# A change to a kernel

A Trainium2 kernel in raw Bass. Each change is traced through the code before it is run; then its result is given, and at the end why.

## The inputs

The reference program's inputs, by name, type and shape:

~~~text
x: float32 [4, 512, 512]
ctx_1024: float32 [4, 512, 256]
mask_BxS2_bf1: bool [4, 512]
L0_attn_Wq_w: float32 [512, 512]
L0_attn_Wq_b: float32 [512]
L0_attn_Wk_w: float32 [32, 512]
L0_attn_Wk_b: float32 [32]
L0_attn_Wv_w: float32 [32, 512]
L0_attn_Wv_b: float32 [32]
L0_xattn_Wq: float32 [128, 256]
L0_xattn_bq: float32 [128]
L0_xattn_Wk: float32 [128, 256]
L0_xattn_bk: float32 [128]
L0_ffn_gate_up_packed: int32 [2816, 64]
L0_ffn_gate_up_scales: float16 [4, 2816]
L0_ffn_down_packed: int32 [512, 176]
L0_ffn_down_scales: float16 [11, 512]
L1_attn_Wqkv_w: float32 [1536, 512]
L1_attn_Wqkv_b: float32 [1536]
L1_attn_out_w: float32 [512, 512]
L1_attn_out_b: float32 [512]
L1_xattn_Wq: float32 [512, 2048]
L1_xattn_Wk: float32 [256, 1024]
L1_xattn_Wv: float32 [256, 1024]
L1_xattn_Wo: float32 [2048, 512]
L1_ffn_Wr: float32 [32, 512]
L1_ffn_U: float32 [32, 512, 16]
L1_ffn_V: float32 [32, 16, 512]
L1_ffn_attr: float32 [32, 32]
L1_ffn_Wa: float32 [1, 32]
~~~

## The kernel

This version passes the check below. Parts that the changes do not touch are left out, as marked.

~~~python
from contextlib import ExitStack
import concourse.bass as bass
from concourse import mybir
P = 128
F32 = mybir.dt.float32
F32R = mybir.dt.float32r
BF16 = mybir.dt.bfloat16
F16 = mybir.dt.float16
I32 = mybir.dt.int32
U32 = mybir.dt.uint32
U8 = mybir.dt.uint8
ALU = mybir.AluOpType
ACT = mybir.ActivationFunctionType
AX = mybir.AxisListType
B, S, D = 4, 512, 512
QT = S // P
T = B * QT
KC = D // P
TOK = B * S
NH, HD = 16, 32
C = 256
CC = C // P
class State:
# ... lines 24 to 37 left out
    def sems(self, *names):
        return [self.sem(n) for n in names]
def tensors(nc, stack):
    def sb(name, shape, dt):
        return stack.enter_context(nc.sbuf_tensor(name, shape, dt))
    def ps(name, shape, dt=F32):
        return stack.enter_context(nc.psum_tensor(name, shape, dt))
# ... lines 45 to 49 left out
    st.x_in = x_in
def layer0_attention(st, *args):
    st.l0_args = args
class Preparation:
    def __init__(self, st, loads, jobs, fills):
        self.st, self.loads, self.jobs, self.fills, self.banks = st, loads, jobs, fills, []
        self.loaded, self.filled, self.turned, self.hi_done, self.lo_done = st.sems(
            "w_loaded", "w_filled", "w_turned", "w_hi", "w_lo")
# ... lines 58 to 65 left out
    def turn(self, pe, j):
        sources, hi, lo = self.jobs[j]
        bank = self.banks[j % len(self.banks)]
# ... lines 69 to 72 left out
        at = 0
        for s in sources:
            rows, cols = s.shape
# ... lines 76 to 120 left out
def norm_to_features(st, name, loads=(), jobs=(), fills=()):
    nc = st.nc
    R = 4
    var_ready, std_ready, chain, xn_ready, turned, hi_done, bank_free = st.sems(
        "var_ready", "std_ready", "norm_chain", "xn_ready", "x_turned", "xT_hi_done", "x_bank_free")
    prep = Preparation(st, loads, jobs, fills)
    with ExitStack() as stack:
        sb, ps = tensors(nc, stack)
# ... lines 129 to 131 left out
        bank = [ps(f"{name}_bank{s}", [P, KC, P]) for s in range(R)]
        prep.banks = [ps(f"{name}_w_bank{s}", [P, 512]) for s in range(R)] if jobs else []
        with nc.Block() as block:
# ... lines 135 to 163 left out
            def _(act):
# ... lines 165 to 168 left out
                for t in range(T):
                    act.wait_ge(turned, t + 1)
                    act.activation(st.xT_hi[:, :, t * P:(t + 1) * P], bank[t % R][:], ACT.Copy).then_inc(hi_done, 1)
            @block.tensor
            def _(pe):
                for j in range(len(jobs)):
                    prep.turn(pe, j)
                for t in range(T):
# ... lines 177 to 181 left out
                    last.then_inc(turned, 1)
def project(st, name, wT_hi, wT_lo, bias, kinds, q_dram, k_dram, v, vh):
# ... lines 184 to 189 left out
    rows = vh * HD
    V_LAG = min(NV, 2)
    projected, hi_done, lo_done, vT_ready, v_turned, v_read = st.sems(
        "projected", "hi_done", "lo_done", "vT_ready", "v_turned", "v_read")
    stored = st.sems("stored_0", "stored_1")
    with ExitStack() as stack:
        sb, ps = tensors(nc, stack)
# ... lines 197 to 199 left out
        bank = [ps(f"{name}_bank{s}", [P, S]) for s in range(2)]
        v_bank = ps(f"{name}_v_bank", [P, QT, P])
        with nc.Block() as block:
            @block.tensor
            def _(pe):
                pe.sem_inc(v_turned, 2)
                with pe.Fori(0, B) as b:
                    def turn_v(n):
                        pe.wait_ge(vT_ready, b * NV + n + 3)
                        pe.wait_ge(v_read, b * NV + n + 1)
# ... lines 210 to 245 left out
            def _(dve):
                dve.sem_inc(lo_done, NQK)
                dve.sem_inc(v_read, 1)
                with dve.Fori(0, B) as b:
                    for f in range(NT):
                        if f >= NQK:
# ... lines 252 to 256 left out
                            last.then_inc(v_read, 1)
# ... lines 258 to 276 left out
class PairAttention:
    R = 6
    def __init__(self, st, stack, name, q_dram, k_dram, v, per_head, out, written_out=0):
        self.written_out = written_out
        self.st, self.q_dram, self.k_dram, self.v, self.per_head, self.out = st, q_dram, k_dram, v, per_head, out
# ... lines 282 to 284 left out
        self.maxed, self.max_read, self.ms_ready, self.mrow_turned, self.mrow_ready, self.scored, self.exp_done = \
            st.sems("maxed", "max_read", "ms_ready", "mrow_turned", "mrow_ready", "scored", "exp_done")
        self.weighed, self.oT_ready, self.turned, self.o_read, self.max_hi_done, self.rden_done, self.on_done = \
            st.sems("weighed", "oT_ready", "turned", "o_read", "max_hi_done", "rden_done", "on_done")
        self.ks_made, self.vs_cleared, self.vs_made, self.v_staged, self.ms_cleared = \
            st.sems("ks_made", "vs_cleared", "vs_made", "v_staged", "ms_cleared")
        self.loaded = st.sems(*(f"qk_loaded_{s}" for s in range(self.R)))
        sb, ps = tensors(st.nc, stack)
# ... lines 293 to 299 left out
        self.on = sb(f"{name}_on", [P, QT, 2, HD], F32)
        self.vs = [sb(f"{name}_vs{s}", [P, QT, 2, self.W], F32) for s in range(2)]
        self.oT = sb(f"{name}_oT", [P, S], F32)
# ... lines 303 to 307 left out
    def rounds(self, eng, body):
        R, NP = self.R, self.NP
# ... lines 310 to 321 left out
    def load(self, sp, p, s):
        b, h = p // (NH // 2), p % (NH // 2)
        cols, rows = bass.ds(b * S, S), bass.ds(h * self.W, self.W)
# ... lines 325 to 327 left out
        for dst, part, src in ((self.qs[s], 0, q_src[0]), (self.ks[s], 2, k_src[0])):
            sp.dma_start(dst[part * HD:part * HD + HD].bitcast(F32), src).then_inc(self.loaded[s], 16)
        for n in range(2):
            sp.dma_start(self.qs[s][(n + 1) * HD:(n + 2) * HD].bitcast(F32), q_src[n]).then_inc(self.loaded[s], 16)
            sp.dma_start(self.ks[s][n * HD:(n + 1) * HD].bitcast(F32), k_src[n]).then_inc(self.loaded[s], 16)
# ... lines 333 to 344 left out
    def maximum(self, pe, p, s, j):
        n, q = j // QT, j % QT
        if j == 0:
            pe.wait_ge(self.loaded[s], 96 // self.R * (p - s) + 96)
# ... lines 349 to 376 left out
    def turn(self, pe, p):
# ... lines 378 to 383 left out
        last.then_inc(self.turned, 1)
    def tensor(self, pe, beside=None):
        R = self.R
# ... lines 387 to 421 left out
    def stage_values(self, pool):
        def stage(p, s):
            b, h = p // (NH // 2), p % (NH // 2) * 2
            reached(pool, self.weighed, p - 1)
            for n in range(2):
                values = self.v[:, bass.ds(b * QT, QT), bass.ds(h + n, 1) if self.per_head else slice(0, 1), :]
# ... lines 428 to 434 left out
    def rows(self, act, p, s):
# ... lines 436 to 439 left out
    def take_oT(self, act, p):
        act.wait_ge(self.weighed, p + 1)
        reached(act, self.turned, p)
        act.activation(self.oT[:], self.o_bank[:], ACT.Copy).then_inc(self.oT_ready, 1)
# ... lines 444 to 478 left out
    def invert(self, dve, p):
        dve.wait_ge(self.turned, p + 1)
        dve.reciprocal(self.rden[:], self.o4[:, :, :, HD:HD + 1]).then_inc(self.rden_done, 1)
    def normalise(self, dve, p):
# ... lines 483 to 485 left out
        dve.tensor_tensor(self.on[:] if self.add else self.dest(p), self.o4[:, :, :, 0:HD],
                          self.rden[:].to_broadcast([P, QT, 2, HD]), ALU.mult).then_inc(self.o_read, 1)
    def add_out(self, dve, p):
        if self.add:
            dve.wait_ge(self.o_read, p + 1)
            dve.tensor_tensor(self.dest(p), self.dest(p), self.on[:], ALU.add).then_inc(self.on_done, 1)
# ... lines 492 to 514 left out
def attend(st, name, q_dram, k_dram, v, per_head, out):
    nc = st.nc
    with ExitStack() as stack:
        att = PairAttention(st, stack, name, q_dram, k_dram, v, per_head, out)
        with nc.Block() as block:
# ... lines 520 to 524 left out
            def _(pe):
# ... lines 526 to 528 left out
                pe.wait_ge(att.ks_made, 1)
# ... lines 530 to 548 left out
    sb, _ = tensors(st.nc, st.ctx)
    st.x = sb("x_res", [P, T, D], F32)
    st.ident = sb("ident", [P, P], F32)
    st.ident_r = sb("ident_r", [P, P], F32R)
def features(st, stack, name):
    st.xT_hi = sb_tensor(st.nc, stack, f"{name}_xT_hi", [P, KC, TOK], F32R)
    st.xT_lo = sb_tensor(st.nc, stack, f"{name}_xT_lo", [P, KC, TOK], F32R)
def column(v):
    return v.rearrange("(p a) -> p a", a=1)
class Ring:
    def __init__(self, st, name, banks, jobs):
        self.st, self.banks, self.jobs = st, banks, jobs
        self.turned, self.hi_done, self.lo_done = st.sems(f"{name}_turned", f"{name}_hi_done", f"{name}_lo_done")
    def turn(self, pe, j):
        sources, hi, lo = self.jobs[j]
        bank = self.banks[j % len(self.banks)]
        reached(pe, self.lo_done, j - len(self.banks) + 1)
        at = 0
        for s in sources:
            rows, cols = s.shape
            last = pe.transpose(bank[0:cols, at:at + rows], s, self.st.ident[0:rows, 0:rows])
            at += rows
        last.then_inc(self.turned, 1)
# ... lines 572 to 575 left out
    def take_hi(self, act, j):
        act.wait_ge(self.turned, j + 1)
# ... lines 578 to 582 left out
    def take_both(self, dve, j):
        dve.wait_ge(self.turned, j + 1)
        dve.tensor_copy(self.jobs[j][1], self.view(j)).then_inc(self.hi_done, 1)
        self.take_lo(dve, j)
class Norm:
    def __init__(self, st, stack, name, xn):
        sb, _ = tensors(st.nc, stack)
        self.st, self.name = st, name
# ... lines 591 to 594 left out
    def begin(self, xn):
        self.xn, self.links, self.groups = xn, 0, {}
        self.chain, self.var_ready, self.std_ready, self.xn_ready = self.st.sems(
# ... lines 598 to 602 left out
    def stats(self, dve, g, tiles):
        for t in range(tiles.start, tiles.stop):
            self.tile_stats(dve, t)
        self.combine(dve, g, tiles)
# ... lines 607 to 620 left out
    def root(self, act, g, tiles):
        act.wait_ge(self.var_ready, g + 1)
        act.activation(self.mv[:, 2, tiles], self.mv[:, 1, tiles], ACT.Sqrt).then_inc(self.std_ready, 1)
    def scales(self, dve, g, known=None):
# ... lines 625 to 631 left out
                          ALU.mult, ALU.add).then_inc(self.xn_ready, 1)
class PackedWeights:
    MAG, SIGN, BASE = 7 << 22, 1 << 31, 124 << 23
    def __init__(self, st, stack, I):
        sb, _ = tensors(st.nc, stack)
# ... lines 637 to 672 stand in the diff
            shift = at - 4 * j
            op = ALU.logical_shift_left if shift >= 0 else ALU.logical_shift_right
            gu_words = self.packed[:].rearrange("p (n c) w -> p c n w", n=2)[:, bass.ds(c, 1), :, :]\
                .rearrange("p a n w -> p (a n) w")
            dn_words = self.dpacked[:, :, bass.ds(c * (P // 8), P // 8)]
# ... lines 678 to 684 left out
    def column_scales(self, dve, c):
        return dve.tensor_copy(self.csc[:, :, 0:2 * KC].rearrange("p r (n k) -> p r n k", n=2),
                               self.scale[:, :, bass.ds(c, 1), 0:2, :].rearrange("p r a n k -> p r (a n) k"))
    def values(self, dve):
        g = self.mag[:].bitcast(F32)
        return dve.scalar_tensor_tensor(self.w32[:], g, 0.25, g, ALU.min, ALU.add)
# ... lines 691 to 693 left out
    def scale_weights(self, act, pieces=range(9)):
        w32, csc = self.w32, self.csc
        for i in pieces:
            part = w32[:, 2, :] if i == 8 else w32[:, i // KC, i % KC * P:(i % KC + 1) * P]
            last = act.activation(part, part, ACT.Identity, bias=csc[:, 1, i:i + 1], scale=csc[:, 0, i:i + 1])
        return last
def batch_tiles(b):
    return slice(b * QT, (b + 1) * QT)
def project_and_attend(st, Wq_w, Wq_b, Wk_w, Wk_b, Wv_w, Wv_b):
    nc, x_in = st.nc, st.x_in
    NF = KC + 1
    q_dram = nc.dram_tensor("l0_q", (2, D, TOK), F32).ap()
    k_dram = nc.dram_tensor("l0_k", (2, HD, TOK), F32).ap()
    NW = D + 2 * HD
    st.carried = ExitStack()
# ... lines 709 to 712 left out
        st.ffn_x = [sb_tensor(nc, under, f"ffn_xA_{part}", [P, 2, KC, S], F32R) for part in ("hi", "lo")]
    later = sb_tensor(nc, st.carried, "fa_raw", [P, 2 * KC * NW])
    with ExitStack() as under:
# ... lines 716 to 718 left out
        k_hi, k_lo = (sb_tensor(nc, under, f"l0_k_{part}", [HD, S], F32R) for part in ("hi", "lo"))
        q_hi, q_lo = ([sb_tensor(nc, under, f"l0_q_{part}{f}", [P, S], F32R) for f in range(KC)]
                      for part in ("hi", "lo"))
    room = 4 * (2 * KC * TOK + 4 * S + 2 * KC * S)
    fa_ctxT = [sb_tensor(nc, st.carried, f"fa_ctxT_{part}", [P, CC, TOK], F32R) for part in ("hi", "lo")]
    fa_wT = [sb_tensor(nc, st.carried, f"fa_wT_{part}", [P, CC, 2 * P], F32R) for part in ("hi", "lo")]
    st.fa_norm = Norm(st, st.carried, "fan", None)
    gate_up_packed, gate_up_scales, down_packed, down_scales = st.ffn_args
    pk = st.packed = PackedWeights(st, st.carried, gate_up_packed.shape[0] // 2)
    st.mix_bytes = 4 * (2 * CC * 2 * P + 13 * T)
    room -= 4 * 2 * CC * TOK + st.mix_bytes + pk.bytes
    st.fa_features = fa_ctxT, fa_wT
    st.fa_raw = (later[:, 0:T * C].rearrange("p (t c) -> p t c", t=T),
                 later[:, T * C:T * C + 2 * C].rearrange("p (n c) -> p n c", n=2))
    ctx_in, fa_Wq, fa_Wk = st.fa_inputs
    with ExitStack() as stack:
        sb, _ = tensors(nc, stack)
# ... lines 736 to 745 stand in the diff
                   st.xT_hi[:, :, t * P:(t + 1) * P], st.xT_lo[:, :, t * P:(t + 1) * P]) for t in range(T)]
        jobs = [([wkv[:, c * P:(c + 1) * P] for c in range(KC)], wT_hi[:, :, D:], wT_lo[:, :, D:])]
        for c in range(KC):
            jobs += [w_jobs[c], x_jobs[c]]
        jobs += x_jobs[KC:]
        ring = Ring(st, "l0r", att.max_bank, jobs)
# ... lines 752 to 758 left out
        fa_ring = Ring(st, "fac", att.max_bank, fa_jobs)
# ... lines 760 to 762 left out
        def last_job(b):
            return job_of(b * QT + QT - 1)
        x_loaded = st.sems(*(f"x_loaded_{b}" for b in range(B)))
        w_loaded, zeroed, made, ident_r_made = st.sems("w_loaded", "ident_zeroed", "ident_made", "ident_r_made")
# ... lines 767 to 774 stand in the diff
        with nc.Block() as block:
            @block.sync
            def _(sp):
                def load_x(b):
                    sp.dma_start(st.x[:, batch_tiles(b), :], x_in[b].rearrange("(q p) d -> p q d", p=P))\
                        .then_inc(x_loaded[b], 16)
                load_x(0)
                sp.dma_start(wkv[0:HD, :], Wk_w).then_inc(w_loaded, 16)
                sp.dma_start(wkv[HD:2 * HD, :], Wv_w).then_inc(w_loaded, 16)
                sp.dma_start(wq, Wq_w.rearrange("(f p) d -> p f d", p=P)).then_inc(w_loaded, 16)
                sp.dma_start(bias[:, 0:KC], Wq_b.rearrange("(f p) -> p f", p=P), allow_slow_non_contiguous=True)\
                    .then_inc(w_loaded, 16)
                for n, w in enumerate((Wk_b, Wv_b)):
                    sp.dma_start(bias[n * HD:(n + 1) * HD, KC:NF], column(w), allow_slow_non_contiguous=True)\
# ... lines 789 to 794 stand in the diff
                    for part, tile in enumerate((k_hi, k_lo)):
                        sp.dma_start(k_dram[part, :, cols], tile[:].bitcast(F32)).then_inc(k_stored, 16)
                    for f in range(KC):
                        sp.wait_ge(lo_done, b * KC + f + 1)
                        for part, tile in enumerate((q_hi, q_lo)):
                            sp.dma_start(q_dram[part, f * P:(f + 1) * P, cols], tile[f][:].bitcast(F32))\
                                .then_inc(q_stored[f], 16)
                    if b == 1:
# ... lines 803 to 805 left out
                        att.first_loads(sp)
# ... lines 807 to 810 left out
                pk.load(sp, gate_up_packed, down_packed, pk_loaded)
# ... lines 812 to 816 left out
                sp.wait_ge(pk_loaded, 32)
            @block.gpsimd
            def _(pool):
                pool.memset(st.ident[:], 0.0).then_inc(zeroed, 1)
                pool.wait_ge(zeroed, 1)
                pool.affine_select(out=st.ident[:], in_=st.ident[:], compare_op=ALU.not_equal, fill=1.0, base=0,
                                   pattern=[[-1, P]], channel_multiplier=1).then_inc(made, 1)
                pool.wait_ge(made, 1)
                att.make_constants(pool)
                pool.wait_ge(v_read, B)
                att.stage_values(pool)
            @block.tensor
            def _(pe):
                def turn_x(t):
                    pe.wait_ge(norm.xn_ready, t + 1)
                    ring.turn(pe, job_of(t))
                def project(b, f):
# ... lines 834 to 842 left out
                    cols = slice(D, D + 2 * HD) if f == 0 else slice((f - 1) * P, f * P)
                    m = 0
                    for c in range(KC):
                        for w, x in ((wT_hi, st.xT_hi), (wT_hi, st.xT_lo), (wT_lo, st.xT_hi)):
                            last = pe.matmul(bank[n % 3][0:cols.stop - cols.start, :], w[:, c, cols],
                                             x[:, c, b * S:(b + 1) * S], start=(m == 0), stop=(m == 3 * KC - 1))
                            m += 1
                    last.then_inc(projected, 1)
# ... lines 851 to 856 stand in the diff
                    last.then_inc(v_turned, 1)
                def maxima(p, tiles):
                    for j in tiles:
                        att.maximum(pe, p, p, j)
                pe.wait_ge(made, 1)
                pe.wait_ge(w_loaded, 16 * 6)
                ring.turn(pe, 0)
                for c in range(KC):
                    ring.turn(pe, 2 * c + 1)
                    turn_x(c)
                for b in range(B - 1):
# ... lines 868 to 870 left out
                    turn_x((b + 1) * QT)
                    project(b, 2)
                    turn_x((b + 1) * QT + 1)
# ... lines 874 to 886 left out
                pe.wait_ge(att.ks_made, 1)
                pe.wait_ge(ident_r_made, 1)
                pe.wait_ge(v_read, B)
# ... lines 890 to 894 left out
                def turn_context(n):
                    if n % 8 >= len(fa_jobs) // 2:
                        return
                    if n == 0:
                        pe.wait_ge(fa_loaded, 48)
                        pe.wait_ge(att.max_read, 8 * att.NP)
# ... lines 901 to 903 left out
            def _(act):
                def take(b, f):
# ... lines 906 to 914 left out
                    act.activation(kv32[:], src[0:2 * HD, :], ACT.Identity, bias=bias[0:2 * HD, KC:NF])
                    reached(act, k_stored, 32 * b)
                    act.activation(k_hi[:], src[0:HD, :], ACT.Identity, bias=bias[0:HD, KC:NF]).then_inc(kv_ready, 1)
                norm.root(act, 0, batch_tiles(0))
                for j in range(last_job(0) + 1):
                    ring.take_hi(act, j)
                for b in range(B - 1):
                    take(b, 0)
                    norm.root(act, b + 1, batch_tiles(b + 1))
                    for f in range(1, NF):
                        take(b, f)
                        for t in AFTER[f]:
                            ring.take_hi(act, job_of((b + 1) * QT + t))
                act.activation(att.warm[:], st.ident[:, 0:1], ACT.Exp)
                for f in range(NF - 1):
# ... lines 930 to 936 stand in the diff
                        if p == first:
                            act.wait_ge(pk_csc, 1)
                            act.wait_ge(pk_f, 1)
                            act.wait_ge(pk_consts, 2)
                        last = pk.scale_weights(act, range(3 * (p - first), 3 * (p - first) + 3))
                        if p == first + 2:
                            last.then_inc(pk_scaled, 1)
                    if p == att.NP - 1:
                        st.fa_norm.root(act, 0, batch_tiles(0))
                att.scalar(act, scale_first_weights)
            @block.vector
            def _(dve):
                def k_low(b):
                    dve.wait_ge(kv_ready, b + 1)
                    dve.tensor_tensor(k_lo[:], kv32[0:HD, :], k_hi[:].bitcast(F32), ALU.subtract)\
                        .then_inc(klo_done, 1)
                def q_low(b, f):
                    dve.wait_ge(hi_done, b * KC + f + 1)
                    dve.scalar_tensor_tensor(q_lo[f][:], bank[(b * NF + f + 1) % 3][:], bias[:, f:f + 1],
# ... lines 956 to 961 stand in the diff
                def prepare(b):
                    dve.wait_ge(x_loaded[b], 16)
                    norm.stats(dve, b, batch_tiles(b))
                def normalise(b):
                    norm.scales(dve, b)
                    for t in range(b * QT, (b + 1) * QT):
                        if b:
                            dve.wait_ge(ring.turned, job_of(t - QT) + 1)
                        norm.normalise(dve, t)
                def reduces(p, tiles):
                    for j in tiles:
                        att.reduce(dve, p, p, j)
                dve.wait_ge(made, 1)
                dve.tensor_copy(st.ident_r[:], st.ident[:]).then_inc(ident_r_made, 1)
# ... lines 976 to 1007 left out
                def unpack_first(p):
                    last = att.NP
                    if p == 2:
                        for row, value in enumerate((4.0, -1.0)):
                            dve.memset(pk.csc[:, row, 2 * KC:], value).then_inc(pk_consts, 1)
                    elif p == 3:
                        dve.wait_ge(pk_loaded, 32)
                        pk.unpack(dve, 0, 0, range(4))
                    elif p == 4:
                        pk.unpack(dve, 0, 0, range(4, 8)).then_inc(pk_mag_in, 1)
                    elif p == 5:
                        pk.unpack(dve, 0, 1, range(4))
                    elif p == last - 14:
                        pk.unpack(dve, 0, 1, range(4, 8)).then_inc(pk_sgn, 1)
# ... lines 1022 to 1029 stand in the diff
                        dve.wait_ge(pk_mag, 1)
                        pk.values(dve).then_inc(pk_f, 1)
                    elif p == last - 11:
                        dve.wait_ge(pk_f, 1)
                        pk.unpack(dve, 1, 0, range(4))
                    elif p == last - 10:
                        pk.unpack(dve, 1, 0, range(4, 8)).then_inc(pk_mag_in, 1)
                    elif p == last - 9:
                        dve.wait_ge(pk_mag_in, 2)
                        pk.exponents(dve)
                    elif p == last - 7:
                        dve.wait_ge(pk_scaled, 1)
                        dve.wait_ge(pk_sgn, 1)
                        pk.put_signs(dve).then_inc(pk_ready, 1)
                    elif p == last - 6:
                        dve.wait_ge(pk_ready, 1)
# ... lines 1046 to 1054 left out
def load_context(st, ctx_in, ctxT_hi, ctxT_lo, more_loads, more_jobs, name):
    with ExitStack() as stack:
        sb, _ = tensors(st.nc, stack)
        raw = sb(f"{name}_ctx", [P, T, C], F32)
# ... lines 1059 to 1064 left out
    st.fa_inputs = ctx_in, Wq, Wk
    st.fa_biases = bq, bk
def mix_by_context(st, bq, bk):
    nc = st.nc
    assert S == D
    with ExitStack() as stack:
        sb, ps = tensors(nc, stack)
# ... lines 1072 to 1076 left out
        norm = st.fa_norm
# ... lines 1078 to 1089 left out
        b_loaded, worked, work_read, hi_done, scored, nmax_ready, exp_done, rden_done, prob_ready = st.sems(
            "b_loaded", "worked", "work_read", "hi_done", "scored", "nmax_ready", "exp_done", "rden_done", "prob_ready")
        pk = st.packed
        pk.norm.begin([t[:] for t in pk.xn])
        mag_in, mag_ready, sgn_ready, f_ready, csc_ready, scaled = st.sems(
            "mag_in", "mag_ready", "sgn_ready", "f_ready", "csc_ready", "scaled")
        jobs, at = [], {}
# ... lines 1097 to 1117 left out
        with nc.Block() as block:
            @block.sync
            def _(sp):
                for n, vec in enumerate((bq, bk)):
                    sp.dma_start(bias[:, n:n + 1], column(vec), allow_slow_non_contiguous=True).then_inc(b_loaded, 16)
                sp.wait_ge(b_loaded, 32)
            @block.tensor
            def _(pe):
# ... lines 1126 to 1143 left out
                def turn_x(b, q):
                    pe.wait_ge(norm.xn_ready, b * QT + q + 1)
                    ring.turn(pe, at["x", b, q])
                def turn_next(q):
                    pe.wait_ge(pk.norm.xn_ready, q + 1)
# ... lines 1149 to 1152 left out
                def mix(b, t):
                    if t == 0:
                        pe.wait_ge(ring.lo_done, at["a", b, QT - 1] + 1)
# ... lines 1156 to 1175 left out
                for b in range(B):
                    more = b + 1 < B
# ... lines 1178 to 1184 left out
                    if more:
                        energies(b + 1, 0)
                    turn_attention(b, 3)
                    if more:
# ... lines 1189 to 1191 left out
                    if more:
                        energies(b + 1, 3)
                    else:
                        turn_next(0)
                        turn_next(1)
                    mix(b, 1)
                    if not more:
# ... lines 1199 to 1211 stand in the diff
                    if b == 0:
                        act.wait_ge(b_loaded, 32)
                    act.wait_ge(worked, qk_use(b, n) + 1)
                    act.activation(hi[n][:], work[n][:], ACT.Identity, bias=bias[:, n:n + 1]).then_inc(hi_done, 1)
                def exponential(b, q):
# ... lines 1217 to 1219 left out
                def normalise(b):
                    act.wait_ge(rden_done, b + 1)
                    for q in range(QT):
                        act.activation(prob[b % 2][:, q, :], prob[b % 2][:, q, :], ACT.Identity,
                                       scale=rden[:, q:q + 1]).then_inc(prob_ready, 1)
                take_qk(0, 0)
                ring.take_hi(act, at["x", 0, 0])
                take_qk(0, 1)
                ring.take_hi(act, at["x", 0, 1])
# ... lines 1229 to 1236 left out
                for b in range(B):
                    more = b + 1 < B
                    if more:
                        take_qk(b + 1, 0)
                    ring.take_hi(act, at["a", b, 0])
                    if more:
                        take_qk(b + 1, 1)
                    for k in range(1, QT):
                        ring.take_hi(act, at["a", b, k])
                    if b == 1:
                        act.wait_ge(csc_ready, 1)
                        act.wait_ge(f_ready, 1)
                        pk.scale_weights(act, range(4))
                    elif b == 2:
                        pk.scale_weights(act, range(4, 9)).then_inc(scaled, 1)
                    if more:
# ... lines 1253 to 1263 stand in the diff
            def _(dve):
                def take_qk(b, n):
                    dve.wait_ge(hi_done, 2 * b + n + 1)
                    dve.scalar_tensor_tensor(lo[n][:], work[n][:], bias[:, n:n + 1], hi[n][:].bitcast(F32),
                                             ALU.add, ALU.subtract).then_inc(work_read, 1)
# ... lines 1269 to 1277 left out
                def normalise(b):
                    norm.scales(dve, b - 1, batch_tiles(0) if b == 0 else None)
                    for q in range(QT):
                        if b:
                            dve.wait_ge(ring.turned, at["x", b - 1, q] + 1)
# ... lines 1283 to 1287 left out
                def take_down():
                    j = at["w", 2]
                    dve.wait_ge(ring.turned, j + 1)
                    dve.tensor_copy(pk.dn[:], ring.view(j)).then_inc(ring.lo_done, 1)
                    dve.sem_inc(ring.hi_done, 1)
                def normalise_next(b):
                    pk.norm.scales(dve, b)
                    for q in range(QT):
                        if b:
                            dve.wait_ge(ring.turned, at["f", q] + 1)
# ... lines 1298 to 1312 left out
                for b in range(B):
                    more = b + 1 < B
                    if more:
                        take_qk(b + 1, 0)
                    ring.take_lo(dve, at["a", b, 0])
                    if more:
                        take_qk(b + 1, 1)
                    for k in range(1, QT):
                        ring.take_lo(dve, at["a", b, k])
                        if b == 1:
                            if k == 1:
                                dve.wait_ge(f_ready, 1)
                            pk.unpack(dve, 2, 0, (2 * k - 2, 2 * k - 1))
                    if more:
                        for q in range(3):
                            maximum(b + 1, q)
                        add(b, 0)
                        maximum(b + 1, 3)
# ... lines 1331 to 1341 stand in the diff
                            ring.take_lo(dve, at["x", b + 1, q])
# ... lines 1343 to 1353 stand in the diff
                        ring.take_lo(dve, at["f", 0])
                        ring.take_lo(dve, at["f", 1])
                        add(b, 1)
                        ring.take_lo(dve, at["f", 2])
                        ring.take_lo(dve, at["f", 3])
                        normalise_next(1)
                        add(b, 2)
                        for t in range(2 * QT, 3 * QT):
                            pk.norm.tile_stats(dve, t)
# ... lines 1363 to 1365 left out
    st.ffn_args = args
# ... lines 1367 to 1369 left out
def four_bit_ffn(st):
    nc, pk = st.nc, st.packed
    NC, w32 = pk.NC, pk.w32
    with ExitStack() as stack:
        sb, ps = tensors(nc, stack)
# ... lines 1375 to 1397 left out
        mag_in, mag_ready, sgn_ready, csc_ready, f_ready, scaled, w_ready, turned, w_hi, turn_read = st.sems(
            "mag_in", "mag_ready", "sgn_ready", "csc_ready", "f_ready", "scaled", "w_ready", "turned",
            "w_hi", "turn_read")
        ysc_ready, y_turned, y_kept = st.sems("ysc_ready", "y_turned", "y_kept")
# ... lines 1402 to 1405 left out
        norm = pk.norm
        norm.begin([t[:] for t in pk.xn])
        gu_done, silu_done, h_ready, h_hi_done, h_lo_done, y_done, y_read, y_zero, sq_done, ms_ready, rms_ready = \
            st.sems("gu_done", "silu_done", "h_ready", "h_hi_done", "h_lo_done", "y_done", "y_read", "y_zero",
# ... lines 1410 to 1418 left out
        with nc.Block() as block:
# ... lines 1420 to 1423 left out
            def _(pe):
                def turn_weights(c, n):
# ... lines 1426 to 1435 left out
                    last.then_inc(turned, 1)
                def gate_up(c, s, b, n, m0, m1):
                    bank = (g_bank, u_bank)[n][b % 2]
# ... lines 1439 to 1448 left out
                def down(c, s, b, t):
# ... lines 1450 to 1460 left out
                def turn_y(t):
                    b = t // QT
                    if t % QT == 0:
                        pe.wait_ge(y_read, KC * (B * (NC - 1) + b + 1) + 2)
                        if t == 0:
                            pe.wait_ge(w_hi, 3 * NC)
# ... lines 1467 to 1472 left out
                def chunk(c, s):
                    known = isinstance(c, int)
                    more = not (known and c == NC - 1)
                    pe.wait_ge(turn_read, 2 * c + 4)
                    for b in range(B):
# ... lines 1478 to 1482 left out
                        def finished(t):
                            if b >= 2 and not more:
                                turn_y(QT * (b - 2) + t)
                            elif known and c == 0 and b < B - 1:
                                if b:
                                    pe.wait_ge(norm.xn_ready, QT * (b - 1) + t + 1)
# ... lines 1489 to 1505 left out
                pe.sem_inc(turned, 3)
# ... lines 1507 to 1520 left out
            def _(act):
# ... lines 1522 to 1524 left out
                def scale_weights(c):
                    act.wait_ge(csc_ready, c + 1)
                    act.wait_ge(f_ready, c + 1)
                    pk.scale_weights(act).then_inc(scaled, 1)
                def take_hi(c, s, n):
                    act.wait_ge(turned, 3 * c + n + 1)
# ... lines 1531 to 1541 left out
                def chunk(c, s):
                    more = not (isinstance(c, int) and c == NC - 1)
# ... lines 1544 to 1593 left out
            def _(dve):
# ... lines 1595 to 1598 left out
                for sem in (mag_ready, csc_ready, f_ready, sgn_ready, w_ready):
                    dve.sem_inc(sem, 2)
                dve.sem_inc(mag_in, 3)
                def magnitudes(c):
                    dve.wait_ge(f_ready, c)
# ... lines 1604 to 1607 left out
                def values(c):
                    dve.wait_ge(scaled, c)
                    pk.column_scales(dve, c).then_inc(csc_ready, 1)
                    dve.wait_ge(mag_ready, c + 1)
                    dve.wait_ge(turned, 3 * c)
                    pk.values(dve).then_inc(f_ready, 1)
# ... lines 1614 to 1649 left out
                def chunk(c, s):
                    known = isinstance(c, int)
                    more = not (known and c == NC - 1)
# ... lines 1653 to 1697 left out
                def normalise(b):
                    for q in range(QT):
                        if b > 1:
                            dve.wait_ge(ring.turned, QT * (b - 2) + q + 1)
# ... lines 1702 to 1733 left out
        last = eng_pe.transpose(bank[:, c * P:(c + 1) * P], source[:, c * P:(c + 1) * P], ident)
    return last
def layer1_attention(st, Wqkv_w, Wqkv_b, out_w, out_b):
    nc = st.nc
    kinds = ["q"] * KC + ["k"] * KC + ["v"] * KC
    q_dram = nc.dram_tensor("l1_q", (2, D, TOK), F32).ap()
    k_dram = nc.dram_tensor("l1_k", (2, D, TOK), F32).ap()
    with ExitStack() as outer:
        sb, _ = tensors(nc, outer)
# ... lines 1743 to 1746 left out
        with ExitStack() as stack:
# ... lines 1748 to 1752 left out
            raw = v[:].rearrange("p t h d -> p (t h d)").rearrange("p (f d) -> p f d", d=D)
# ... lines 1754 to 1766 left out
def sb_tensor(nc, stack, name, shape, dt=F32):
    return stack.enter_context(nc.sbuf_tensor(name, shape, dt))
def output_projection(st, ao, w_hi, w_lo, bias):
    nc = st.nc
    with ExitStack() as stack:
        sb, ps = tensors(nc, stack)
# ... lines 1773 to 1776 left out
        bank = [ps(f"op_bank{s}", [P, D]) for s in range(2)]
        copied, turned, hi_done, lo_done, done, read, biased = st.sems(
            "op_copied", "op_turned", "op_hi", "op_lo", "op_done", "op_read", "op_biased")
        with nc.Block() as block:
# ... lines 1781 to 1786 left out
            def _(pe):
                def turn_a(t, s):
                    pe.wait_ge(copied, t + 1)
                    pe.wait_ge(lo_done, t + 1)
                    turn_tile(pe, turn[s], a32[s], st.ident[:]).then_inc(turned, 1)
# ... lines 1792 to 1810 left out
            def _(act):
                act.sem_inc(done, 2)
                with act.Fori(0, T // 2) as j:
                    for s in range(2):
                        t = 2 * j + s
                        act.wait_ge(turned, t + 1)
# ... lines 1817 to 1819 left out
            def _(dve):
# ... lines 1821 to 1830 left out
                def add(t, s):
# ... lines 1832 to 1834 left out
                    dve.tensor_tensor(xt, bank[s][:], xt, ALU.add).then_inc(read, 1)
# ... lines 1836 to 1847 left out
def routed_mixture(st, Wr, U, V, attr, Wa, out):
    nc = st.nc
    NS, R = Wr.shape[0], U.shape[2]
# ... lines 1851 to 1854 left out
        sb, ps = tensors(nc, stack)
# ... lines 1856 to 2118 left out
def cross_attention(st, ctx_in, mask, Wq, Wk, Wv, Wo):
    nc = st.nc
    HX = 128
# ... lines 2122 to 2125 left out
    scale = HX ** -0.5
    with ExitStack() as stack:
        sb, ps = tensors(nc, stack)
# ... lines 2129 to 2134 left out
        PIECE = KC // 2 * NR * HX
        assert PIECE == 2 * CC * HX == D
        raw = [sb(f"xa_raw{n}", [P, PIECE], F32) for n in range(2)]
# ... lines 2138 to 2185 left out
        with nc.Block() as block:
            @block.sync
            def _(sp):
                def load(g):
                    for i, n in enumerate(STAGING):
# ... lines 2191 to 2197 left out
                        elif i < 3:
                            rows = slice((i - 1) * D // 2, i * D // 2)
# ... lines 2200 to 2211 left out
            def _(pool):
# ... lines 2213 to 2215 left out
                def split_weights(g):
                    loaded = ((64 * g + 32, 0), (32 * g + 16, 1), (64 * g + 48, 0), (32 * g + 32, 1), (64 * g + 64, 0))
# ... lines 2218 to 2549 left out
        st = State(nc, ctx)
# ... lines 2551 to 2575 left out
~~~

## The check

Each version is built for the chip and then run in the instruction-level simulator with its race detector on. The run must end, and the outputs must be finite and agree with the reference within bounds. A version can fail by a data race, a semaphore race, a deadlock, NaN or inf, wrong values, a read of memory that it has not written, or a refusal by the build. The simulator fills memory that was never written with NaN and refuses most reads of bytes that still belong to an earlier tile.

## Change 1, to the kernel above

~~~diff
--- before.py
+++ after.py
@@ -637,36 +637,43 @@
         self.NC = NC = I // P
         self.packed = sb("ffn_packed", [P, 2 * NC, D // 8], I32)
         self.dpacked = sb("ffn_dpacked", [P, KC, I // 8], I32)
-        raw = sb("ffn_raw_scales", [P, 160], F16)
-        self.gu_raw = raw[:, 0:2 * NC * KC].rearrange("p (k f) -> p k f", k=KC)
-        self.dn_raw = raw[:, 2 * NC * KC:3 * NC * KC].rearrange("p (c o) -> p c o", o=KC)
         self.scale = sb("ffn_scale", [P, 2, NC, 3, KC], F32)
         self.csc = sb("ffn_csc", [P, 2, 3 * KC], F32)
         self.mag = sb("ffn_mag", [P, 3, D], I32)
         self.sgn = sb("ffn_sgn", [P, 3, D], I32)
         self.w32 = sb("ffn_w32", [P, 3, D], F32)
+        self.scale_rows = 2 * NC * KC, NC * KC
         self.gu_hi = sb("ffn_gu_hi0", [P, 2, KC, P], F32R)
         self.gu_lo = sb("ffn_gu_lo0", [P, 2, KC, P], F32R)
         self.dn = sb("ffn_dn0", [P, D], F32R)
         self.xn = [sb(f"ffn_xn{q}", [P, D], F32) for q in range(QT)]
         self.norm = Norm(st, stack, "ffn", None)
-        self.bytes = 4 * (2 * NC * D // 8 + KC * I // 8 + 80 + 6 * NC * KC + 6 * KC + 9 * D + 4 * KC * P + D + QT * D
+        self.bytes = 4 * (2 * NC * D // 8 + KC * I // 8 + 6 * NC * KC + 6 * KC + 9 * D + 4 * KC * P + D + QT * D
                           + 13 * T)
     def load(self, sp, gate_up, down, loaded):
         sp.dma_start(self.packed[:], gate_up.rearrange("(f p) w -> p f w", p=P)).then_inc(loaded, 16)
         sp.dma_start(self.dpacked[:], down.rearrange("(o p) w -> p o w", p=P)).then_inc(loaded, 16)
-    def load_scales(self, act, gate_up, down, loaded):
-        for k in range(KC):
-            act.dma_start(self.gu_raw[:, k, :], gate_up[k].rearrange("(f p) -> p f", p=P),
-                          allow_slow_non_contiguous=True).then_inc(loaded, 16)
-        for o in range(KC):
-            act.dma_start(self.dn_raw[:, :, o], down[:, o * P:(o + 1) * P].rearrange("c p -> p c"),
-                          allow_slow_non_contiguous=True).then_inc(loaded, 16)
-    def make_scales(self, dve, made):
-        gu = self.gu_raw.rearrange("p k (n c) -> p c n k", n=2)
+    def scale_tile(self, part, converted):
+        return self.scale_room[converted][0:self.scale_rows[part], part * P:(part + 1) * P]
+    def load_scales(self, sp, gate_up, down, loaded):
+        sp.dma_start(self.scale_tile(0, False), gate_up.rearrange("k (f p) -> (k f) p", p=P)).then_inc(loaded, 16)
+        sp.dma_start(self.scale_tile(1, False), down.rearrange("c (o p) -> (c o) p", p=P)).then_inc(loaded, 16)
+    def convert_scales(self, dve, converted):
+        for part in range(2):
+            dve.tensor_copy(self.scale_tile(part, True), self.scale_tile(part, False)).then_inc(converted, 1)
+    def turn_scales(self, pe, bank, ident):
+        at = 0
+        for part, rows in enumerate(self.scale_rows):
+            last = pe.transpose(bank[:, at:at + rows], self.scale_tile(part, True), ident[0:rows, 0:rows])
+            at += rows
+        return last
+    def make_scales(self, dve, turned, made):
+        n = self.scale_rows[0]
+        gu = turned[:, 0:n].rearrange("p (k n c) -> p c n k", k=KC, n=2)
         for row, by in enumerate((4.0, -1.0)):
             dve.tensor_scalar(self.scale[:, row, :, 0:2, :], gu, by, None, ALU.mult).then_inc(made, 1)
-        dve.tensor_copy(self.scale[:, 0, :, 2, :], self.dn_raw).then_inc(made, 1)
+        dve.tensor_copy(self.scale[:, 0, :, 2, :], turned[:, n:n + self.scale_rows[1]]
+                        .rearrange("p (c o) -> p c o", o=KC)).then_inc(made, 1)
     def unpack(self, dve, c, part, pieces=range(8)):
         dst, keep, at = ((self.mag, self.MAG, 22), (self.sgn, self.SIGN - (1 << 32), 28))[part]
         for j in pieces:
@@ -736,10 +743,13 @@
         sb("l0_rest", [P, room // 4], F32)
         v = sb("l0_v", [P, T, 1, HD], F32)
         bias = sb("l0_bias", [P, NF], F32)
+        scales = sb("l0_scales", [P, sum(pk.scale_rows)], F32)
         att = PairAttention(st, stack, "l0s", q_dram, k_dram, v, False, st.x, written_out=2)
         wq = att.pT[:, 0, :, :]
+        pk.scale_room = att.on[:].rearrange("p q n d -> p (q n d)").bitcast(F16), att.oT
         norm = Norm(st, stack, "l0n", [att.pT[:, 1, s, :] for s in range(QT)])
         bank, v_bank = att.score_bank, att.t_bank
+        scale_bank = v_bank[:, 2 * HD * QT:]
         w_jobs = [([wq[:, f, c * P:(c + 1) * P] for f in range(KC)], wT_hi[:, c, 0:D], wT_lo[:, c, 0:D])
                   for c in range(KC)]
         x_jobs = [([norm.xn[t % QT][:, c * P:(c + 1) * P] for c in range(KC)],
@@ -767,8 +777,8 @@
         projected, kv_ready, klo_done, hi_done, lo_done, v_turned, v_read = st.sems(
             "projected", "kv_ready", "klo_done", "hi_done", "lo_done", "v_turned", "v_read")
         k_stored, fa_loaded = st.sems("k_stored", "fa_loaded")
-        pk_loaded, pk_scales_loaded, pk_scales_made, pk_consts, pk_mag_in, pk_mag, pk_sgn, pk_csc, pk_f, pk_scaled, \
-            pk_ready = st.sems("pk_loaded", "pk_scales_loaded", "pk_scales_made", "pk_consts", "pk_mag_in", "pk_mag",
+        pk_loaded, pk_scales_loaded, pk_scales_converted, pk_scales_made, pk_consts, pk_mag_in, pk_mag, pk_sgn, pk_csc, pk_f, pk_scaled, \
+            pk_ready = st.sems("pk_loaded", "pk_scales_loaded", "pk_scales_converted", "pk_scales_made", "pk_consts", "pk_mag_in", "pk_mag",
                                "pk_sgn", "pk_csc", "pk_f", "pk_scaled", "pk_ready")
         st.fa_norm.begin(None)
         q_stored = st.sems(*(f"q_stored_{f}" for f in range(KC)))
@@ -789,6 +799,7 @@
                         .then_inc(w_loaded, 16)
                 for b in range(1, B):
                     load_x(b)
+                pk.load_scales(sp, gate_up_scales, down_scales, pk_scales_loaded)
                 for b in range(B):
                     cols = slice(b * S, (b + 1) * S)
                     sp.wait_ge(klo_done, b + 1)
@@ -851,6 +862,9 @@
                 def turn_v(b):
                     pe.wait_ge(kv_ready, b + 1)
                     reached(pe, v_read, b)
+                    if b == 2:
+                        pe.wait_ge(pk_scales_converted, 2)
+                        pk.turn_scales(pe, scale_bank, st.ident)
                     for q in range(QT):
                         last = pe.transpose(v_bank[:, q * 2 * HD:(q + 1) * 2 * HD], kv32[:, q * P:(q + 1) * P],
                                             st.ident[0:2 * HD, 0:2 * HD])
@@ -930,7 +944,6 @@
                     take(B - 1, f)
                 att.rows(act, 0, 0)
                 take(B - 1, NF - 1)
-                pk.load_scales(act, gate_up_scales, down_scales, pk_scales_loaded)
                 def scale_first_weights(p):
                     first = att.NP - 11
                     if first <= p < first + 3:
@@ -956,6 +969,11 @@
                                              q_hi[f][:].bitcast(F32), ALU.add, ALU.subtract).then_inc(lo_done, 1)
                 def take_v(b):
                     dve.wait_ge(v_turned, b + 1)
+                    if b == 1:
+                        dve.wait_ge(pk_scales_loaded, 32)
+                        pk.convert_scales(dve, pk_scales_converted)
+                    elif b == 2:
+                        dve.tensor_copy(scales[:], scale_bank[:, 0:sum(pk.scale_rows)])
                     dve.tensor_copy(v[:, batch_tiles(b), 0, :],
                                     v_bank[:, 0:QT * 2 * HD].rearrange("p (q d) -> p q d", q=QT)[:, :, HD:])\
                         .then_inc(v_read, 1)
@@ -1022,8 +1040,6 @@
                     elif p == last - 13:
                         dve.wait_ge(pk_mag_in, 1)
                         pk.exponents(dve).then_inc(pk_mag, 1)
-                        dve.wait_ge(pk_scales_loaded, 16 * 2 * KC)
-                        pk.make_scales(dve, pk_scales_made)
                     elif p == last - 12:
                         dve.wait_ge(pk_scales_made, 3)
                         pk.column_scales(dve, 0).then_inc(pk_csc, 1)
@@ -1199,13 +1215,10 @@
                         turn_next(2)
                         turn_next(3)
                     mix(b, 2)
-                    if more:
-                        turn_x(b + 1, 0)
-                        turn_x(b + 1, 1)
                     mix(b, 3)
                     if more:
-                        turn_x(b + 1, 2)
-                        turn_x(b + 1, 3)
+                        for q in range(QT):
+                            turn_x(b + 1, q)
             @block.scalar
             def _(act):
                 def take_qk(b, n):
@@ -1253,11 +1266,13 @@
                         for q in range(QT):
                             exponential(b + 1, q)
                         norm.root(act, b, batch_tiles(b + 1))
+                        if b == 2:
+                            pk.norm.root(act, 0, batch_tiles(0))
                         normalise(b + 1)
                         for q in range(QT):
                             ring.take_hi(act, at["x", b + 1, q])
-                        if b:
-                            pk.norm.root(act, b - 1, batch_tiles(b - 1))
+                    else:
+                        pk.norm.root(act, 1, batch_tiles(1))
                 for q in range(QT):
                     ring.take_hi(act, at["f", q])
             @block.vector
@@ -1331,11 +1346,6 @@
                         norm.stats(dve, b, batch_tiles(b + 1))
                         invert(b + 1)
                         add(b, 1)
-                        if b == 0:
-                            pk.column_scales(dve, 1).then_inc(csc_ready, 1)
-                            pk.values(dve).then_inc(f_ready, 1)
-                        else:
-                            pk.norm.stats(dve, b - 1, batch_tiles(b - 1))
                         normalise(b + 1)
                         add(b, 2)
                         for q in range(2):
@@ -1343,11 +1353,16 @@
                         add(b, 3)
                         for q in range(2, QT):
                             ring.take_lo(dve, at["x", b + 1, q])
-                        if b == 1:
+                        if b == 0:
+                            pk.column_scales(dve, 1).then_inc(csc_ready, 1)
+                            pk.values(dve).then_inc(f_ready, 1)
+                        elif b == 1:
                             pk.unpack(dve, 2, 0, (6, 7)).then_inc(mag_in, 1)
                         elif b == 2:
                             dve.wait_ge(scaled, 1)
                             pk.put_signs(dve)
+                        if b:
+                            pk.norm.stats(dve, b - 1, batch_tiles(b - 1))
                     else:
                         normalise_next(0)
                         add(b, 0)
~~~

### Trace

**Step 1. The diff, hunk by hunk.**
- `PackedWeights.__init__`: `ffn_raw_scales` (320 bytes per partition) goes, `scale_rows` arrives, and `bytes` loses `80` words.
- Methods: `load_scales` now does two DMAs into `scale_room[0]`. New are `scale_tile`, `convert_scales` (F16 to F32, `converted` +1 twice) and `turn_scales` (two transposes). `make_scales` takes a new argument `turned` and keeps three increments of `made`.
- `project_and_attend` set-up: new SBUF tile `scales`, `pk.scale_room` over `att.on` and `att.oT`, and `scale_bank` over the upper part of `v_bank`.
- Semaphores: `pk_scales_converted` is added.
- SP: `pk.load_scales` goes after the x loads. ACT loses its call.
- PE `turn_v`: at `b == 2` it waits and calls `turn_scales`.
- DVE `take_v`: at `b == 1` it converts, at `b == 2` it copies `scale_bank` to `scales`.
- DVE `unpack_first`, `last - 13`: the wait on `pk_scales_loaded` and the call `pk.make_scales(dve, pk_scales_made)` are removed.
- `mix_by_context`: PE moves `turn_x`, ACT moves `pk.norm.root`, DVE moves `column_scales`, `values` and `pk.norm.stats`.

**Step 2. Shapes of the new tiles.** `att.on` is `[P, QT, 2, HD]` F32, so 256 words, or 512 F16 elements after the bitcast. `scale_tile(part, False)` uses columns 0 to 255, which fit. `oT` is `[P, 512]` F32 and columns 0 to 255 fit. Rows: the old buffer held 3·NC·KC values within 160, so NC ≤ 13. Then `scale_rows[0]` = 8·NC ≤ 104, within 128 partitions and within `ident`. Its transposed columns total at most 156. The DRAM views `k (f p) -> (k f) p` and `c (o p) -> (c o) p` give 8·NC and 4·NC rows of 128, matching the tiles. Source and destination are both F16, so a DMA on the SP queue needs no cast.

**Step 3. Do the transposes fit the bank?** `scale_bank` starts at column 2·HD·QT = 256. 256 + 156 = 412 columns, under 512 fp32. The printed lines leave out the shape of `t_bank`, so only this arithmetic is available. Each transpose writes fp32 and the value transposes write columns 0 to 255, so the two sets are disjoint. Per the Trainium skill's PSUM page, clearing written-bits does not clear data, so the later value transposes leave the scale columns intact.

**Step 4. Can PE write that bank while DVE reads it?** At `b = 2`, PE passes `reached(pe, v_read, b)`, that is `v_read` 2, which `take_v(1)` raises with its last copy. The scale transposes then precede the value transposes, and the last of those raises `v_turned` to 3. PE matmuls complete in program order, as the TensorE page of the Trainium skill states, so `v_turned` ≥ 3 covers the scale transposes. DVE reads `scale_bank` after `dve.wait_ge(v_turned, 3)`. Its `v_read` increment is on the following copy. PE waits for that in `turn_v(3)`, whose target columns are disjoint from `scale_bank`; the bank question rests on DVE finishing both copies in its strict FIFO. The order closes.

**Step 5. Is there a cycle around `pk_scales_converted`?** DVE at `take_v(1)` waits for `pk_scales_loaded` 32. SP issues two DMAs of 16 each before its first `sp.wait_ge(klo_done, 1)`, so the count is met without help. Conversion follows and raises 1 and 1. PE waits for 2 in `turn_v(2)`, after needing `take_v(1)` anyway. No cycle appears here. `made` is waited for by PE before any transpose, so `ident` is ready.

**Step 6. Who else uses `att.on` and `att.oT`?** `oT` is written by `take_oT` only after `weighed` ≥ 1, and PE reaches that after all the `turn_v` calls. `on` is written by `normalise` only when `self.add`; otherwise `dest(p)` is used. Those attention uses follow the scales in PE order. `make_constants` on Pool is left out; no line shown names these tiles there.

**Step 7. Who now fills `self.scale`, and who raises `pk_scales_made`?** Before the change, the sole printed call was `pk.make_scales(dve, pk_scales_made)` at `p == last - 13`, removed here. Searching the added lines for `make_scales(` finds only the definition `def make_scales(self, dve, turned, made)`. No added line calls it. `scales` is written at `take_v(2)` by `dve.tensor_copy(scales[:], ...)` and no added line reads it.

**Step 8. Could a left-out line hold the call?** Left-out lines are unchanged by the diff. A call fitting the new signature needs three arguments, the middle one being the tile created by this change, so it would have to be an added line. An old-form call with two arguments would raise a Python error, and it would have raised `made` in the passing code too. `pk_scales_made` is a local obtained from `st.sems` in the same function, and its only increments were the `then_inc(made, 1)` lines in `make_scales`: two in the loop and one on the copy, three in all.

**Step 9. Follow it to the wait.** The unchanged lines read:
`elif p == last - 12:` / `dve.wait_ge(pk_scales_made, 3)` / `pk.column_scales(dve, 0).then_inc(pk_csc, 1)`.
With `last = att.NP`, DVE reaches this during the attention rounds. The value stays 0 and 3 is required, so DVE stops for good. ACT at `first = att.NP - 11` has `act.wait_ge(pk_csc, 1)`, raised only after that wait, so ACT stops too. PE then starves for DVE maxima. The stale or unwritten `self.scale` would be read by `column_scales`, but that instruction sits behind the blocked wait and never runs.

**Step 10. The rest, briefly: `mix_by_context`.** DVE raises `csc_ready` and `f_ready` at the end of `b = 0`, ahead of its own `dve.wait_ge(f_ready, 1)` at `b = 1, k = 1` and ACT's waits there. `pk.norm.stats(0)` is at the end of `b = 1` and ACT's `root(0)` at `b == 2`; `stats(1)` is at the end of `b = 2` and `root(1)` in the last trip. PE moves `turn_x(b+1, 0..1)` behind `mix(b, 3)`, while DVE takes those x jobs before `add(b, 3)`; the wait lines inside `mix` are partly left out, yet `mix(b, 3)` is issued after `mix(b, 2)` and `add(b, 2)` precedes the take, so no cycle shows. None of this is reached.

**Step 11. Space.** `pk.bytes` falls by 320 together with the tile that was removed, so `l0_rest` grows by the 320 bytes freed. `scales` adds 12·NC words, at most 624 bytes. The total cannot be formed from the printed lines.

**Step 12. Weighing.** The missing `make_scales` call makes `dve.wait_ge(pk_scales_made, 3)` unmeetable on every schedule. Nothing before it in the run shows a race or an illegal operand. The forecast is a hang in the layer 0 attention at round `att.NP - 12`.

Verdict before the run: it deadlocks (chance of passing: 3 in 100).

### Result

The version deadlocked.

~~~text
DeadlockException: Deadlock detected!
simulate(): machine quiescent with 34 timeline(s) still parked — deadlock:
  core 0 I-16111: parked on SemWait { wait: SyncWait { sync_type: semaphore, id: 105, ant_name: Some("scored_6"), wait_mode: sem_ge_reg, wait_value: None, wait_reg: Some("SP_tmp_294") }, receive_overhead_ns: 0 }
  core 0 I-16126: parked on SemWait { wait: SyncWait { sync_type: semaphore, id: 107, ant_name: Some("weighed_8"), wait_mode: sem_ge_reg, wait_value: None, wait_reg: Some("Pool_tmp_453") }, receive_overhead_ns: 8 }
  core 0 I-2052: parked on SemWait { wait: SyncWait { sync_type: semaphore, id: 101, ant_name: Some("max_read_2"), wait_mode: sem_ge_imm, wait_value: Some(185), wait_reg: None }, receive_overhead_ns: 29 }
  core 0 I-3300: parked on SemWait { wait: SyncWait { sync_type: semaphore, id: 105, ant_name: Some("scored_6"), wait_mode: sem_ge_imm, wait_value: Some(172), wait_reg: None }, receive_overhead_ns: 8 }
[cut]
~~~

## Trying a fix

Steps 7 to 9 found the fault: nothing raises `pk_scales_made`. The cut message shows waiters only, such as `max_read_2` at 185 and `scored_6` at 172, not that semaphore. The repair must call `make_scales` with `scales`; round `last - 13` keeps its old place.

~~~diff
--- before.py
+++ after.py
@@ -1041,4 +1041,5 @@
                         dve.wait_ge(pk_mag_in, 1)
                         pk.exponents(dve).then_inc(pk_mag, 1)
+                        pk.make_scales(dve, scales, pk_scales_made)
                     elif p == last - 12:
                         dve.wait_ge(pk_scales_made, 3)
~~~

The call raises `pk_scales_made` three times on DVE, one round before its wait for 3, so `pk_csc` follows. `scales` was written in `take_v(2)`; its next copy raises `v_read` to 3, PE waits for that in `turn_v(3)`, and DVE waits for `v_turned` 4, so the reads are ordered. No space is added. The risk left is the regrouped `mix_by_context`, never reached before, whose wait counts are partly left out; its printed order closes. Chance of passing: 90 in 100.

The patched version passed the check.

The pass confirms that the missing call was the fault and that `mix_by_context`, not reached before, runs as regrouped; the patched version was not run on a chip. The patch cures the fault: it supplies the three increments and fills `self.scale` from the tile that the change made. It adds no wait and gives up no part of the change. That "its printed order closes" rested partly on left-out lines of `mix`; the hunks were tested only together.

## Why change 1 failed

A wait for at least 3 needs increments that add up to at least 3 and can come before it. The rule comes from the code: before the change, `pk.make_scales(dve, pk_scales_made)` at `last - 13` supplied them ahead of `dve.wait_ge(pk_scales_made, 3)`. A chip would hang too (not run); the Trainium skill's page on debugging hangs lists unsatisfiable semaphore waits as a cause.

The trace in hindsight. The forecast was right. Step 7 decided it, and steps 8 and 9 carried it to the wait; steps 7 and 8 hold, and so does what step 9 says of the wait on DVE. Steps 3, 6 and 10 rested partly on left-out lines: the shape of `t_bank`, the body of `make_constants`, and the waits inside `mix`. Step 9's account of ACT stopping at `pk_csc` is not shown in the printed message, which names no engine for its wait on `scored_6` at 172; if that wait is ACT's, ACT stopped there, for want of scores from PE. The patched version keeps the rest of the change, so its pass settles the doubts of steps 3, 6, 10 and 11 for the simulator.

To carry over. When a change moves where a value is produced and removes the old call, search the added lines for a call of the new method, and add up the increments left for each wait on its semaphore.
